# A change to a kernel

A Trainium2 kernel in raw Bass. Each change is traced through the code before it is run; then its result is given, and at the end why.

## The inputs

From the reference program:

~~~python
kernel_name = 'mk_vit_tower_cls_d1_tok_img1024_r4_c936fc'
~~~

The reference program's inputs, by name, type and shape:

~~~text
x: float32 [16, 3, 112, 112]
cls_tok: float32 [1, 1, 256]
L0_tok_W: float32 [256, 768]
L0_tok_b: float32 [256]
L0_attn_Wqkv: float32 [768, 256]
L0_attn_bqkv: float32 [768]
L0_attn_Wo: float32 [256, 256]
L0_attn_bo: float32 [256]
L0_ffn_w1: float32 [1024, 256]
L0_ffn_b1: float32 [1024]
L0_ffn_w2: float32 [256, 1024]
L0_ffn_b2: float32 [256]
~~~

## The kernel

This version passes the check below. Parts that the changes do not touch are left out, as marked.

~~~python
from contextlib import ExitStack
import concourse.bass as bass
from concourse import mybir
ALU = mybir.AluOpType
ACT = mybir.ActivationFunctionType
AX_X = mybir.AxisListType.X
F32 = mybir.dt.float32
F32R = mybir.dt.float32r
F16 = mybir.dt.float16
F8 = mybir.dt.float8e4
P = 128
IMAGES, TOKENS, D = 16, 50, 256
PATCHES = TOKENS - 1
TILE = 2 * TOKENS
TILES = IMAGES * TOKENS // TILE
PATCH_DIM = 768
KP = PATCH_DIM // P
KD = D // P
HEADS, HD = 16, 16
CHUNK = 3 * HD
QKV = HEADS * CHUNK
QUADS, QTOK = 4, 25
ROWS = QTOK * HEADS
# ... lines 24 to 27 left out
EXACT = 3
FF = 4 * D
KF = FF // P
EPS = 1e-5
SCALE = float(HD) ** -0.5
# ... lines 33 to 39 stand in the diff
    return (PB[b][1] - PB[b][0]) * P
def cols_of(b):
    return (PB[b][1] - PB[b][0]) * 2 * PATCHES
def piece(b, c):
    return slice(*CHUNKS[b][c])
def build(nc, xt0, xt1, xt2, wt, wqkvt, wot, w1t, w2t, columns, bqkv_rows, bo_rows, b2_rows, identity, v_rows, out):
    xt = [xt0, xt1, xt2]
    with ExitStack() as ctx:
        def sb(name, shape, dt=F32):
            return ctx.enter_context(nc.sbuf_tensor(name, shape, dt))
        def sem(name):
            return ctx.enter_context(nc.semaphore(name))
        def halves(name, shape):
            return sb(name + "_hi", shape, F32R), sb(name + "_lo", shape, F32R)
        x0_sb = sb("x0_sb", [P, KP, cols_of(0)])
        x1_sb = sb("x1_sb", [P, KP, cols_of(1)])
        x2_sb = sb("x2_sb", [P, KP, cols_of(2)])
        x_sb = [x0_sb, x1_sb, x2_sb]
        w_sb = sb("w_sb", [P, KP, D])
        wqkv_sb = sb("wqkv_sb", [P, KD, QKV])
# ... lines 60 to 65 stand in the diff
        cols = sb("cols", [P, 2 * KD + KF])
        tok_col, cls_col, b1_col = cols[:, 0:KD], cols[:, KD:2 * KD], cols[:, 2 * KD:]
        ident = sb("ident", [P, P])[:, :]
        bqkv_sb = sb("bqkv_sb", [P, QKV])
        bo_sb = sb("bo_sb", [P, D])
        b2_sb = sb("b2_sb", [P, D])
        b2_q = sb("b2_q", [P, D], F16)
        minus_half = sb("minus_half", [P, 1])
# ... lines 74 to 80 stand in the diff
        h1 = h0_bo
        stats = sb("stats", [P, 2, 2, 6])
        mv = sb("mv", [P, 2, 2, 2])
        var_eps = sb("var_eps", [P, 2, 2])
        rstd = sb("rstd", [P, 2, 2])
        shift_by = sb("shift_by", [P, 2, 2])
        xn2 = sb("xn2", [P, 2, D])
        qkv_sb = sb("qkv_sb", [P, 2, QKV])
# ... lines 89 to 91 left out
        shifted = sb("shifted", [P, 2, QH // 2, 2 * TOKENS])
        probs = sb("probs", [P, 2, QH // 2, P])
        probsT = sb("probsT", [P, 2, QH, TOKENS])
        att = sb("att", [P, 2, HEADS, 32])
        rsum = sb("rsum", [P, 2, HEADS])
# ... lines 97 to 104 stand in the diff
        psum = ctx.enter_context(nc.psum_tensor("psum", [P, 8, 512], F32))
        p_scores = psum[:, 0:2, :].rearrange("p b (g s) -> p b g s", s=SLOT)
        p_slots = psum[:, 0:2, :].rearrange("p b (g s) -> p (b g) s", s=SLOT)
        p_probsT = psum[:, 2:4, :]
        p_turn2 = psum[:, 3, 0:KD * P]
        p_att = psum[:, 4, :]
        p_wide = psum[:, 5:7, :]
# ... lines 112 to 128 stand in the diff
        ident_in = sem("ident_in")
        cols_in = sem("cols_in")
        bqkv_in = sem("bqkv_in")
        bo_in = sem("bo_in")
        b2_in = sem("b2_in")
        v_stored = sem("v_stored")
        v_in = [sem(f"v_in{s}") for s in range(2)]
# ... lines 136 to 142 stand in the diff
        pe_att_even = sem("pe_att_even")
        pe_att = sem("pe_att")
        pe_valsT = sem("pe_valsT")
        pe_proj = sem("pe_proj")
        pe_turn2 = sem("pe_turn2")
        pe_ff1 = sem("pe_ff1")
        pe_ff2 = sem("pe_ff2")
        dve_init = sem("dve_init")
# ... lines 151 to 159 stand in the diff
        qT_done = sem("qT_done")
        kT_done = sem("kT_done")
        max_done = sem("max_done")
        shifted_done = sem("shifted_done")
        att_turned = sem("att_turned")
        rsum_done = sem("rsum_done")
        valsT_done = sem("valsT_done")
        h1_done = sem("h1_done")
# ... lines 168 to 174 stand in the diff
        w2q_done = sem("w2q_done")
        hf_done = sem("hf_done")
        h0_done = sem("h0_done")
        probs_done = sem("probs_done")
        probsT_done = sem("probsT_done")
        xn2_done = sem("xn2_done")
        xn2T_hi_done = sem("xn2T_hi_done")
        hq_done = sem("hq_done")
        pool_init = sem("pool_init")
        zeros_done = sem("zeros_done")
        pads_done = sem("pads_done")
        w1_lo_done = sem("w1_lo_done")
        eps1_done = sem("eps1_done")
        rstd1_done = sem("rstd1_done")
        h0bo_done = sem("h0bo_done")
        vals_done = sem("vals_done")
        eps2_done = sem("eps2_done")
        rstd2_done = sem("rstd2_done")
# ... lines 193 to 201 stand in the diff
        def v_keys(s):
            rows = v_rows[s].rearrange("j n w -> (j n w)").rearrange("(u q e) -> q u e", q=2 * TOKENS, e=CHUNK)
            return rows[:, :, 2 * HD:]
        def by_quads(x, t):
            return x[:, :, t].rearrange("p k (j n) -> p k j n", j=QUADS)
        block = ctx.enter_context(nc.Block())
        @block.sync
        def _(sp):
            def load_w(c):
                kc = piece(0, c)
                sp.dma_start(w_sb[:, kc, :], wt[:, kc, :]).then_inc(w_in[c], 16)
# ... lines 213 to 222 stand in the diff
            sp.dma_start(bo_sb[:, :], bo_rows).then_inc(bo_in, 16)
            for c in range(len(CHUNKS[2])):
                load_x(2, c)
            sp.dma_start(wo_sb[:, :, :], wot).then_inc(wo_in, 16)
            sp.dma_start(b2_sb[:, :], b2_rows).then_inc(b2_in, 16)
            sp.dma_start(w1_sb[:, :, :], w1t).then_inc(w1_in, 16)
            sp.wait_ge(pool_init, 4)
            for t in range(TILES):
                s = t % 2
                sp.wait_ge(qkv_done, t + 1)
                if t >= 2:
                    sp.wait_ge(v_in[s], 16 * (t // 2))
                for j in range(QUADS):
                    sp.dma_start(v_rows[s, j], qkv_sb[32 * j:32 * j + QTOK, s]).then_inc(v_stored, 16)
                sp.wait_ge(v_stored, 16 * QUADS * (t + 1))
                if t >= 2:
                    sp.wait_ge(pe_att, t - 1)
                sp.dma_start(v_sb[LEAD:LEAD + 2 * TOKENS, s, :, 0:HD], v_keys(s)).then_inc(v_in[s], 16)
                if t == 1:
                    sp.dma_start(w2_sb[:, :, :], w2t).then_inc(w2_in, 16)
            for t in range(TILES):
                sp.wait_ge(out_done, t + 1)
                for j in range(QUADS):
                    first = t * TILE + j * QTOK
                    sp.dma_start(out[first:first + QTOK, :],
                                 out_sb[32 * j:32 * j + QTOK, t % 4]).then_inc(out_stored[t % 4], 16)
            for stored in out_stored:
                sp.wait_ge(stored, 16 * QUADS * (TILES // 4))
        @block.tensor
        def _(pe):
            def product(dst, lhsT, rhs, first, last):
                pe.matmul(dst, lhsT[0], rhs[0], start=first, stop=False)
                pe.matmul(dst, lhsT[0], rhs[1], start=False, stop=False)
                return pe.matmul(dst, lhsT[1], rhs[0], start=False, stop=last)
            def keep_busy(n, bank):
                for _ in range(n):
                    pe.matmul(psum[:, bank, 0:IDLE_N].rearrange("p (r n) -> p r n", n=P), idle_in[:, :],
                              idle_in[:, :].unsqueeze(1).to_broadcast([P, IDLE_N // P, P]), start=True, stop=True)
            def patch(b, m, ks):
                n = cols_of(b)
                dst = psum[:, patch_bank(b, m), 0:n]
                for k in ks:
                    c = [a for a, z in CHUNKS[b]].index(k) if k in [a for a, z in CHUNKS[b]] else None
                    if c is not None:
                        pe.wait_ge(x_in[b][c], 16)
# ... lines 268 to 296 stand in the diff
                    pe.wait_ge(probsT_done, 3)
                    pe.wait_ge(h0_done, t)
                else:
                    pe.wait_ge(probsT_done, 2 * (t - 3) + 1)
# ... lines 301 to 334 stand in the diff
                pe.wait_ge(kT_done, t + 1)
                if t == 0:
                    pe.wait_ge(dve_init, 1)
                else:
                    pe.wait_ge(shifted_done, 2 * t)
                for g in range(QH):
                    for j in range(QUADS):
                        a, b = j % 2, j // 2
                        last = pe.matmul(p_scores[64 * a:64 * a + TOKENS, b, g, 0:TOKENS],
                                         qT[32 * j:32 * j + HD, t % 2, TOKENS * g:TOKENS * (g + 1)],
                                         kT[32 * j:32 * j + HD, t % 2, LEAD + TOKENS * g:LEAD + TOKENS * (g + 1)],
                                         start=True, stop=True)
                last.then_inc(pe_scores, 1)
# ... lines 348 to 357 stand in the diff
                        pe.wait_ge(xn2T_done, t - 2)
                if t >= 1:
                    pe.wait_ge(probsT_done, 2 * t - 1 + b)
                for i in range(QH // 2):
                    last = pe.transpose(p_probsT[:, b, i * P:(i + 1) * P], probs[:, b, i, :], ident)
                last.then_inc(pe_probsT, 1)
            def attend(t, odd):
                if odd:
                    pe.wait_ge(pe_att_even, t + 1)
                else:
                    pe.wait_ge(v_in[t % 2], 16 * (t // 2 + 1))
                    pe.wait_ge(probsT_done, 2 * t + 2)
                    if t == 0:
                        pe.wait_ge(hf_done, KD + 1)
                        pe.wait_ge(pool_init, 4)
# ... lines 373 to 375 left out
                for i in range(QH // 2):
                    for j in range(QUADS):
                        g = 2 * i + odd
                        last = pe.matmul(p_att[32 * j:32 * j + 32, TOKENS * g:TOKENS * (g + 1)],
                                         v_sb[rows, t % 2, QH // 2 * j + i, :],
                                         probsT[rows, j // 2, 2 * i + j % 2, :], start=True, stop=True)
                last.then_inc(pe_att if odd else pe_att_even, 1)
# ... lines 383 to 394 stand in the diff
                last.then_inc(pe_valsT, 1)
            def project(t):
                if t == 0:
                    pe.wait_ge(wo_in, 16)
                pe.wait_ge(valsT_done, t + 1)
                for k in range(KD):
                    last = pe.matmul(p_proj, valsT[:, t % 2, k].rearrange("p j n -> p (j n)"), wo_sb[:, k, :],
                                     start=(k == 0), stop=(k == KD - 1))
                last.then_inc(pe_proj, 1)
# ... lines 404 to 413 stand in the diff
            def ff1(n, iteration):
# ... lines 415 to 436 stand in the diff
                return psum[:, t % 2, 0:D]
            def ff2(t, iteration):
                if t == 0:
                    pe.wait_ge(w2q_done, 1)
                pe.wait_ge(hq_done, KF * (batch_of(FB, t) + 1))
                pe.wait_ge(shifted_done, min(2 * TILES, 2 * iteration + 2))
                if t >= 2:
                    pe.wait_ge(ff16_done, t - 1)
                for k in range(KF):
                    last = pe.matmul(p_ff2(t), hq[:, k, t].rearrange("p j n -> p (j n)"), w2_q[:, k, :], start=(k == 0), stop=(k == KF - 1))
# ... lines 447 to 461 stand in the diff
            qkv(1, 1)
            scores(0)
            for a, z in CHUNKS[1][1:]:
                for m in range(KD):
                    patch(1, m, range(a, z))
# ... lines 467 to 491 stand in the diff
                    qkv(i + 1, 0)
                    if i >= 3:
# ... lines 494 to 506 stand in the diff
                if i + 1 == TILES:
                    ff2(0, i)
# ... lines 509 to 532 stand in the diff
            dve.memset(idle_in[:, :].bitcast(F32), 0.0).then_inc(idle_ready, 1)
            dve.memset(psum[:, 0:2, :].rearrange("p b n -> p (b n)"), 0.0).then_inc(dve_init, 1)
# ... lines 535 to 544 stand in the diff
                dve.bn_stats(stats[:, 0, t % 2], h0[:, t % 2]).then_inc(stats1_done, 1)
            def gather1(t):
                dve.wait_ge(stats1_done, t + 1)
                if t >= 2:
                    dve.wait_ge(rstd1_done, t - 1)
                dve.bn_aggr(mv[:, 0, t % 2], stats[:, 0, t % 2]).then_inc(mv1_done, 1)
            def scale_qkv(t):
# ... lines 552 to 558 left out
                dve.scalar_tensor_tensor(qkv_sb[:, t % 2].rearrange("p (n c) -> p n c", n=2),
                                         p_wide[:, :, 0:QKV // 2], rstd[:, 0, t % 2:t % 2 + 1],
                                         bqkv_sb[:, :].rearrange("p (n c) -> p n c", n=2),
                                         ALU.mult, ALU.add).then_inc(qkv_done, 1)
            def turn_q(t):
                dve.wait_ge(qkv_done, t + 1)
# ... lines 565 to 581 left out
            def shift(t, b):
# ... lines 583 to 588 left out
                dve.tensor_tensor(shifted[:, b].rearrange("p i (g s) -> p (i g) s", s=TOKENS),
                                  p_scores[:, b, :, 0:TOKENS], m, ALU.subtract).then_inc(shifted_done, 1)
# ... lines 591 to 598 left out
            def add_attention(t):
                dve.wait_ge(pe_proj, t + 1)
                dve.wait_ge(h0bo_done, t + 1)
                dve.tensor_tensor(h1[:, t], p_proj, h0_bo[:, t], ALU.add).then_inc(h1_done, 1)
            def measure2(t):
                dve.wait_ge(h1_done, t + 1)
                dve.bn_stats(stats[:, 1, t % 2], h1[:, t]).then_inc(stats2_done, 1)
            def gather2(t):
                dve.wait_ge(stats2_done, t + 1)
                if t >= 2:
# ... lines 609 to 617 stand in the diff
                    dve.wait_ge(b2q_done, 1)
                if t >= 2:
                    dve.wait_ge(out_done, t - 1)
                dve.tensor_tensor(ff16[:, t % 2], psum[:, t % 2, 0:D], b2_q[:, :],
                                  ALU.add).then_inc(ff16_done, 1)
# ... lines 623 to 629 stand in the diff
            gather1(1)
            scale_qkv(0)
            dve.wait_ge(pool_init, 3)
            turn_q(0)
            turn_k(0)
            scale_qkv(1)
            maxima(0)
            shift(0, 0)
            shift(0, 1)
            turn_q(1)
            turn_k(1)
            low_w1(0)
# ... lines 642 to 648 stand in the diff
            gather1(2)
            low_w1(1)
            scale_qkv(2)
            turn_q(2)
            turn_k(2)
            measure1(3)
            gather1(3)
# ... lines 656 to 662 stand in the diff
                    invert(i - 1)
                    if i + 2 < TILES:
                        measure1(i + 2)
                        gather1(i + 2)
                maxima(i)
# ... lines 668 to 674 left out
                    turn_q(i + 1)
                    turn_k(i + 1)
                if i == 2:
                    measure1(i + 2)
                    gather1(i + 2)
# ... lines 680 to 686 stand in the diff
            invert(TILES - 1)
            round_out(1)
# ... lines 689 to 696 stand in the diff
            def high(dst, src):
                return act.activation(dst, src, ACT.Copy)
            def embed(b, m):
                act.wait_ge(pe_patch, KD * b + m + 1)
                if b == 0 and m == 0:
                    act.wait_ge(cols_in, 16)
                if m == 0:
                    act.wait_ge(pads_done, b + 1)
                images = hf[b][:, m].rearrange("p (i s) -> p i s", s=2 * 32)
                patches = psum[:, patch_bank(b, m), 0:cols_of(b)].rearrange("p (i s) -> p i s", s=PATCHES)
# ... lines 707 to 716 stand in the diff
                    act.wait_ge(stats1_done, t - 1)
                    act.wait_ge(h0bo_done, t - 1)
                act.activation(h0[:, t % 2], p_h0(t), ACT.Copy).then_inc(h0_done, 1)
            def normalise2(t):
# ... lines 721 to 732 left out
            def copy_probs(t, b):
# ... lines 734 to 737 left out
                act.activation(probsT[:, b], p_probsT[:, b, :].rearrange("p (g s) -> p g s", s=SLOT)[:, :, 0:TOKENS],
                               ACT.Copy).then_inc(probsT_done, 1)
            def copy_vals(t):
                act.wait_ge(pe_valsT, t + 1)
                if t >= 2:
                    act.wait_ge(pe_proj, t - 1)
                turned = p_valsT.rearrange("p (k j n) -> p (k j) n", k=KD, n=32)[:, :, 0:QTOK]
                act.activation(valsT[:, t % 2].rearrange("p k j n -> p (k j) n")[:, :, 0:QTOK], turned,
                               ACT.Copy).then_inc(valsT_done, 1)
# ... lines 747 to 756 stand in the diff
                act.wait_ge(pe_ff1, n + 1)
                if n == 0:
                    act.wait_ge(pool_init, 5)
                act.activation(hq[:, m, a:b].rearrange("p t j n -> p (t j) n")[:, :, 0:QTOK],
# ... lines 761 to 773 stand in the diff
            embed(1, 1)
            copy_probs(0, 0)
            copy_probs(0, 1)
            act.wait_ge(w1_in, 16)
            high(w1_h[0][:, 0], w1_sb[:, 0]).then_inc(w1_hi_done, 1)
# ... lines 779 to 796 stand in the diff
                if i >= 3:
                    copy_vals(i - 1)
                exponentials(i, 0)
                exponentials(i, 1)
                copy_probs(i, 0)
# ... lines 802 to 822 stand in the diff
            for n in range(16, 24):
                relu(n)
        @block.gpsimd
        def _(pool):
            pool.memset(minus_half[:, :], -0.5)
            pool.memset(mean_by[:, :], 1.0 / D).then_inc(pool_init, 1)
            def fill_hf(b):
                pool.memset(hf[b], 0.0).then_inc(zeros_done, 1)
                if b == 0:
                    pool.wait_ge(cols_in, 16)
                pool.wait_ge(zeros_done, b + 1)
                for k in range(KD):
                    first = hf[b][:, k].rearrange("p (i s) -> p i s", s=2 * 32)[:, :, 0]
                    cls = pool.tensor_copy(first, cls_col[:, k:k + 1].to_broadcast([P, columns_of(b) // 64]))
                cls.then_inc(pads_done, 1)
            pool.memset(v_sb[:, :, :, :], 0.0).then_inc(pool_init, 1)
            pool.memset(kT[:, :, 0:LEAD], 0.0)
            pool.memset(probs[:, :, :, :], 0.0).then_inc(pool_init, 1)
# ... lines 841 to 843 left out
            fill_hf(2)
            pool.wait_ge(pool_init, 2)
            pool.memset(v_sb[:, :, :, HD:HD + 1], 1.0).then_inc(pool_init, 1)
            def low(dst, src, hi):
# ... lines 848 to 854 stand in the diff
                pool.tensor_scalar(var_eps[:, norm, s], mv[:, norm, t % 2, 1:2], EPS, 0.0,
                                   ALU.add, ALU.add).then_inc(eps_done, 1)
                pool.wait_ge(eps_done, t + 1)
                pool.tensor_tensor(rstd[:, norm, s], var_eps[:, norm, s], minus_half[:, :],
# ... lines 859 to 861 left out
                pool.wait_ge(rstd_done, t + 1)
                pool.tensor_scalar(shift_by[:, norm, s], mv[:, norm, t % 2, 0:1], rstd[:, norm, s], -1.0,
                                   ALU.mult, ALU.mult).then_inc(shift_done, 1)
            def norm1(t):
# ... lines 866 to 877 stand in the diff
                scale_of(1, t, mv2_done, eps2_done, rstd2_done, shift2_done)
            def add_bo(t):
                if t == 0:
                    pool.wait_ge(bo_in, 16)
                pool.wait_ge(h0_done, t + 1)
                pool.tensor_tensor(h0_bo[:, t], h0[:, t % 2], bo_sb[:, :], ALU.add).then_inc(h0bo_done, 1)
# ... lines 884 to 889 left out
            def finish(t):
# ... lines 891 to 893 left out
                pool.tensor_tensor(out_sb[:, t % 4], ff16[:, t % 2], h1[:, t], ALU.add).then_inc(out_done, 1)
# ... lines 895 to 898 left out
            for k in range(KD):
                low_wqkv(k)
            pool.memset(hq[:, :, :, :, :].rearrange("p m t j n -> p (m t j n)").bitcast(F32), 0.0).then_inc(pool_init, 1)
            for i in range(TILES):
# ... lines 903 to 916 stand in the diff
            finish(1)
            norm2(TILES - 1)
            for t in range(2, TILES):
                finish(t)
def kernel(x, cls_tok, L0_tok_W, L0_tok_b, L0_attn_Wqkv, L0_attn_bqkv, L0_attn_Wo, L0_attn_bo,
# ... lines 922 to 933 left out
    patches = (np.asarray(x).reshape(IMAGES, 3, side, 16, side, 16).transpose(1, 3, 5, 0, 2, 4)
               .reshape(KP, P, IMAGES * PATCHES).transpose(1, 0, 2))
    arrays = {f"xt{b}": np.ascontiguousarray(patches[:, :, 2 * PATCHES * s:2 * PATCHES * e])
              for b, (s, e) in enumerate(PB)}
    arrays.update({
        "wt": blocks(np.asarray(L0_tok_W).T),
        "wqkvt": blocks(np.asarray(L0_attn_Wqkv).T),
# ... lines 941 to 952 left out
    v_rows = nc.dram_tensor("v_rows", (2, QUADS, QTOK, QKV), F32, kind="Internal").ap()
    out = nc.dram_tensor("out_0", (IMAGES * TOKENS, D), F32, kind="ExternalOutput").ap()
    build(nc, *args, v_rows, out)
    r = run(nc, [{f"in_{n}": a for n, a in arrays.items()}], core_ids=[0])
    return r.results[0]["out_0"].reshape(IMAGES, TOKENS, D)
~~~

## The check

Each version is built for the chip and then run in the instruction-level simulator with its race detector on. The run must end, and the outputs must be finite and agree with the reference within bounds. A version can fail by a data race, a semaphore race, a deadlock, NaN or inf, wrong values, a read of memory that it has not written, or a refusal by the build. The simulator fills memory that was never written with NaN and refuses most reads of bytes that still belong to an earlier tile.

## Change 1, to the kernel above

~~~diff
--- before.py
+++ after.py
@@ -33,7 +33,8 @@
 CHUNKS = [[(0, 2), (2, 4), (4, 5), (5, 6)], [(0, 2), (2, 4), (4, 6)], [(0, 2), (2, 4), (4, 6)]]
 CHUNKS_BEFORE = [0, 4, 7]
 PB = [(0, 2), (2, 5), (5, 8)]
-FB = [(0, 3), (3, 6), (6, 8)]
+FB = [(0, 2), (2, 5), (5, 8)]
+EXACT_FF = 0
 def batch_of(batches, t):
     return [n for n, (a, b) in enumerate(batches) if a <= t < b][0]
 def columns_of(b):
@@ -60,6 +61,7 @@
         w1_sb = sb("w1_sb", [P, KD, FF])
         w2_sb = sb("w2_sb", [P, KF, D])
         wo_sb = sb("wo_sb", [P, KD, D])
+        wqkv_c = sb("wqkv_c", [P, KD, QKV])
         wqkv_h = halves("wqkv", [P, KD, QKV])
         w1_h = halves("w1", [P, KD, FF])
         w2_q = sb("w2_q", [P, KF, D], F8)
@@ -74,7 +76,6 @@
         idle_in = sb("idle_in", [P, P], F32R)
         mean_by = sb("mean_by", [P, P])
         hf = [sb(f"hf{b}", [P, KD, columns_of(b)])[:, :, :] for b in range(3)]
-        hfc = [sb(f"hfc{b}", [P, KD, columns_of(b)])[:, :, :] for b in range(3)]
         hf_h = [None, halves("hf1", [P, KD, columns_of(1)]), halves("hf2", [P, KD, columns_of(2)])]
         h0 = sb("h0", [P, 2, D])
         h0_bo = sb("h0_bo", [P, TILES, D])
@@ -97,8 +98,8 @@
         rmax = sb("rmax", [P, 2, QH])
         vals = sb("vals", [P, 2, HEADS, HD])
         valsT = sb("valsT", [P, 2, KD, QUADS, 32])
-        xn2T_h = halves("xn2T", [P, KD, FB[-1][0], TILE])
-        xn2T_last = sb("xn2T_last", [P, KD, TILES - FB[-1][0], TILE])
+        xn2T = sb("xn2T", [P, KD, FB[EXACT_FF][1], TILE])
+        xn2T_h = halves("xn2T", [P, KD, TILES - FB[EXACT_FF][1], TILE])
         hq = sb("hq", [P, KF, TILES, QUADS, 32], F8)
         out_sb = x1_sb[:, :, :].rearrange("p k n -> p (k n)")[:, 0:4 * D].rearrange("p (s d) -> p s d", s=4)
         ff16 = x2_sb[:, 0, 0:D].bitcast(F16).rearrange("p (s d) -> p s d", s=2)
@@ -112,17 +113,16 @@
         p_valsT = psum[:, 7, 0:KD * P]
         p_proj = psum[:, 7, 0:D]
         def patch_bank(b, m):
-            return ((5, 6), (4, 7), (5, 6))[b][m]
+            return ((5, 6), (4, 7), (7, 5))[b][m]
         def p_h0(t):
-            return psum[:, (7, 4, 3)[t] if t < 3 else 2, 0:D]
-        def p_mean(b):
-            return psum[:, 3 if b == 0 else 7, 0:columns_of(b)]
+            return psum[:, (2, 3, 3)[t] if t < 3 else 2, 0:D]
+        p_wmean = psum[:, 2:4, 0:QKV // 2]
         def quads(x, t, k):
             b = batch_of(PB, t)
             return x[b][:, k, P * (t - PB[b][0]):P * (t - PB[b][0] + 1)]
         x_in = [[sem(f"x{b}_in{c}") for c in range(len(CHUNKS[b]))] for b in range(3)]
         w_in = [sem(f"w_in{c}") for c in range(len(CHUNKS[0]))]
-        wqkv_in = sem("wqkv_in")
+        wqkv_in = [sem(f"wqkv_in{k}") for k in range(KD)]
         wo_in = sem("wo_in")
         w1_in = sem("w1_in")
         w2_in = sem("w2_in")
@@ -136,7 +136,7 @@
         out_stored = [sem(f"out_stored{s}") for s in range(4)]
         pe_patch = sem("pe_patch")
         pe_h0 = sem("pe_h0")
-        pe_mean = sem("pe_mean")
+        pe_wmean = sem("pe_wmean")
         pe_qkv = sem("pe_qkv")
         pe_scores = sem("pe_scores")
         pe_probsT = sem("pe_probsT")
@@ -151,9 +151,9 @@
         idle_ready = sem("idle_ready")
         b2q_done = sem("b2q_done")
         wqkv_lo_done = sem("wqkv_lo_done")
-        hfc_done = sem("hfc_done")
-        hfc_hi_done = sem("hfc_hi_done")
-        hfc_lo_done = sem("hfc_lo_done")
+        wqkv_c_done = sem("wqkv_c_done")
+        hf_hi_done = sem("hf_hi_done")
+        hf_lo_done = sem("hf_lo_done")
         stats1_done = sem("stats1_done")
         mv1_done = sem("mv1_done")
         qkv_done = sem("qkv_done")
@@ -168,7 +168,7 @@
         stats2_done = sem("stats2_done")
         mv2_done = sem("mv2_done")
         xn2T_done = sem("xn2T_done")
-        xn2T_last_done = sem("xn2T_last_done")
+        xn2T_lo_done = sem("xn2T_lo_done")
         ff16_done = sem("ff16_done")
         wqkv_hi_done = sem("wqkv_hi_done")
         w1_hi_done = sem("w1_hi_done")
@@ -193,9 +193,12 @@
         shift2_done = sem("shift2_done")
         out_done = sem("out_done")
         ff1_order = [(f, m) for f in range(len(FB)) for m in range(KF)]
-        ff1_at = {5: [0, 1], 6: [3, 4], 7: [6, 7]}
-        ff1_mid = {5: [2], 6: [5]}
+        ff1_at = {4: [0, 1], 5: [3, 4], 6: [6, 7], 7: [8, 9]}
+        ff1_mid = {4: [2], 5: [5], 6: []}
         ff1_bank = [0, 1, 0, 0, 1, 0, 0, 1] + [n % 2 for n in range(8, KF * len(FB))]
+        def xn2T_out(t):
+            n = FB[EXACT_FF][1]
+            return (xn2T_done, t + 1) if t < n else (xn2T_lo_done, t - n + 1)
         def ff1_drained(n):
             same = [p for p in range(n) if ff1_bank[p] == ff1_bank[n]]
             return same[-1] + 1 if same else 0
@@ -213,10 +216,11 @@
             def load_x(b, c):
                 kc = piece(b, c)
                 sp.dma_start(x_sb[b][:, kc, :], xt[b][:, kc, :]).then_inc(x_in[b][c], 16)
+            for k in range(KD):
+                sp.dma_start(wqkv_sb[:, k, :], wqkvt[:, k, :]).then_inc(wqkv_in[k], 16)
             for c in range(len(CHUNKS[0])):
                 load_w(c)
                 load_x(0, c)
-            sp.dma_start(wqkv_sb[:, :, :], wqkvt).then_inc(wqkv_in, 16)
             sp.dma_start(bqkv_sb[:, :], bqkv_rows).then_inc(bqkv_in, 16)
             for c in range(len(CHUNKS[1])):
                 load_x(1, c)
@@ -268,29 +272,30 @@
                         if b == 0:
                             pe.wait_ge(w_in[c], 16)
                     if k == 0 and b == 1:
-                        pe.wait_ge(h0_done, 2)
+                        pe.wait_ge(dve_init, 2)
                     if k == 0 and b == 2:
-                        pe.wait_ge(qkv_done, 2 + m)
+                        if m == 0:
+                            pe.wait_ge(hf_done, 2 * KD)
+                        else:
+                            pe.wait_ge(qkv_done, 4)
                     last = pe.matmul(dst, w_sb[:, k, m * P:(m + 1) * P], x_sb[b][:, k, :],
                                      start=(k == 0), stop=(k == KP - 1))
                     if k == KP - 1:
                         last.then_inc(pe_patch, 1)
-            def mean_of(b):
-                pe.wait_ge(hf_done, KD * (b + 1))
-                if b == 0:
-                    pe.wait_ge(pool_init, 1)
-                elif b == 2:
-                    pe.wait_ge(h1_done, 1)
-                for k in range(KD):
-                    last = pe.matmul(p_mean(b), mean_by[:, :], hf[b][:, k, :], start=(k == 0), stop=(k == KD - 1))
-                last.then_inc(pe_mean, 1)
+            def means_of_weights(k):
+                pe.wait_ge(wqkv_in[k], 16)
+                pe.wait_ge(pool_init, 1)
+                for n in range(2):
+                    last = pe.matmul(p_wmean[:, n], mean_by[:, :], wqkv_sb[:, k, n * QKV // 2:(n + 1) * QKV // 2],
+                                     start=(k == 0), stop=(k == KD - 1))
+                if k == KD - 1:
+                    last.then_inc(pe_wmean, 1)
             def turn_h0(t):
                 b = batch_of(PB, t)
                 pe.wait_ge(hf_done, KD * (b + 1))
-                if t == 0:
+                if t <= 1:
+                    pe.wait_ge(wqkv_c_done, KD)
                     pe.wait_ge(ident_in, 16)
-                elif t == 1:
-                    pe.wait_ge(dve_init, 2)
                 elif t == 2:
                     pe.wait_ge(probsT_done, 2)
                 elif t <= 4:
@@ -301,34 +306,30 @@
                 for k in range(KD):
                     last = pe.transpose(p_h0(t)[:, k * P:(k + 1) * P], quads(hf, t, k), ident)
                 last.then_inc(pe_h0, 1)
-            def qkv(t, n, first=0):
+            def qkv(t, n):
                 b = batch_of(PB, t)
-                if n == first:
+                if n == 0:
                     if t < EXACT:
-                        pe.wait_ge(hfc_done, KD * (b + 1))
-                        if t == 0:
-                            pe.wait_ge(wqkv_in, 16)
-                            pe.wait_ge(hf_done, KD)
+                        pe.wait_ge(hf_done, KD * (b + 1))
+                        pe.wait_ge(wqkv_c_done, KD)
                     else:
-                        pe.wait_ge(hfc_lo_done, KD * b)
+                        pe.wait_ge(hf_lo_done, KD * b)
                         pe.wait_ge(wqkv_lo_done, KD)
                     if t >= 1:
                         pe.wait_ge(qkv_done, t)
-                    if t >= 3:
+                    if t == 4:
                         pe.wait_ge(hf_done, 3 * KD)
-                if t == 2 and n == 0:
-                    pe.wait_ge(hf_done, 2 * KD + 1)
                 if t - 1 in ff1_at:
                     pe.wait_ge(hq_done, ff1_at[t - 1][n] + 1)
                 part = slice(n * QKV // 2, (n + 1) * QKV // 2)
                 for k in range(KD):
                     if t < EXACT:
-                        last = pe.matmul(p_wide[:, n, 0:QKV // 2], quads(hfc, t, k), wqkv_sb[:, k, part],
+                        last = pe.matmul(p_wide[:, n, 0:QKV // 2], quads(hf, t, k), wqkv_c[:, k, part],
                                          start=(k == 0), stop=(k == KD - 1))
                     else:
                         last = product(p_wide[:, n, 0:QKV // 2], [quads([h and h[half] for h in hf_h], t, k) for half in range(2)],
                                        [w[:, k, part] for w in wqkv_h], k == 0, k == KD - 1)
-                if n != first:
+                if n == 1:
                     last.then_inc(pe_qkv, 1)
             def scores(t):
                 pe.wait_ge(qT_done, t + 1)
@@ -348,10 +349,11 @@
             def turn_probs(t, b):
                 pe.wait_ge(probs_done, 2 * t + b + 1)
                 if b == 0:
-                    if t >= 2:
-                        pe.wait_ge(h0_done, min(TILES, t + 3))
+                    if t != 1:
+                        pe.wait_ge(h0_done, {0: 1, 2: 5, 3: 5}.get(t, min(TILES, t + 3)))
                 else:
-                    pe.wait_ge(hfc_done, KD)
+                    if t == 0:
+                        pe.wait_ge(h0_done, 2)
                     if t == 1:
                         pe.wait_ge(h0_done, 3)
                     if t >= 3:
@@ -383,12 +385,10 @@
             def turn_vals(t):
                 pe.wait_ge(vals_done, t + 1)
                 if t == 0:
-                    pe.wait_ge(hfc_done, 2 * KD)
+                    pe.wait_ge(hf_done, 2 * KD + 1)
                     pe.wait_ge(pool_init, 4)
                 else:
                     pe.wait_ge(h1_done, t)
-                    if t == 1:
-                        pe.wait_ge(hfc_done, 3 * KD)
                 for k in range(KD):
                     heads = vals[:, t % 2, 8 * k:8 * k + 8, :].rearrange("p c d -> p (c d)")
                     last = pe.transpose(p_valsT[:, k * P:(k + 1) * P], heads, ident)
@@ -404,10 +404,8 @@
             def turn2(t):
                 pe.wait_ge(xn2_done, t + 1)
                 pe.wait_ge(probsT_done, 2 * min(TILES, t + 3))
-                if t > FB[-1][0]:
-                    pe.wait_ge(xn2T_last_done, t - FB[-1][0])
-                elif t >= 1:
-                    pe.wait_ge(xn2T_done, t)
+                if t >= 1:
+                    pe.wait_ge(*xn2T_out(t - 1))
                 for k in range(KD):
                     last = pe.transpose(p_turn2[:, k * P:(k + 1) * P], xn2[:, t % 2, k * P:(k + 1) * P], ident)
                 last.then_inc(pe_turn2, 1)
@@ -415,22 +413,22 @@
                 f, m = ff1_order[n]
                 a, b = FB[f]
                 if n == 0:
+                    pe.wait_ge(w1_in, 16)
+                elif n == KF:
                     pe.wait_ge(w1_lo_done, KD)
-                if f == len(FB) - 1:
-                    pe.wait_ge(xn2T_last_done, b - a)
-                else:
-                    pe.wait_ge(xn2T_done, b)
+                pe.wait_ge(*xn2T_out(b - 1))
                 pe.wait_ge(qkv_done, min(TILES, iteration + 1))
                 if ff1_drained(n):
                     pe.wait_ge(hq_done, ff1_drained(n))
                 for k in range(KD):
                     dst = p_wide[:, ff1_bank[n], 0:(b - a) * TILE]
-                    if f == len(FB) - 1:
+                    if f == EXACT_FF:
                         last = pe.matmul(dst, w1_sb[:, k, m * P:(m + 1) * P],
-                                         xn2T_last[:, k].rearrange("p t n -> p (t n)"), start=(k == 0), stop=(k == KD - 1))
+                                         xn2T[:, k].rearrange("p t n -> p (t n)"), start=(k == 0), stop=(k == KD - 1))
                     else:
+                        a0 = FB[EXACT_FF][1]
                         last = product(dst, [w[:, k, m * P:(m + 1) * P] for w in w1_h],
-                                       [x[:, k, a:b].rearrange("p t n -> p (t n)") for x in xn2T_h],
+                                       [x[:, k, a - a0:b - a0].rearrange("p t n -> p (t n)") for x in xn2T_h],
                                        k == 0, k == KD - 1)
                 last.then_inc(pe_ff1, 1)
             def p_ff2(t):
@@ -447,15 +445,16 @@
                 last.then_inc(pe_ff2, 1)
             pe.wait_ge(idle_ready, 1)
             keep_busy(12, 7)
+            for k in range(KD):
+                means_of_weights(k)
             for a, z in CHUNKS[0]:
                 for m in range(KD):
                     patch(0, m, range(a, z))
             keep_busy(8, 7)
-            mean_of(0)
             turn_h0(0)
-            turn_h0(1)
             qkv(0, 0)
             qkv(0, 1)
+            turn_h0(1)
             for m in range(KD):
                 patch(1, m, range(*CHUNKS[1][0]))
             qkv(1, 0)
@@ -467,25 +466,24 @@
             turn_probs(0, 0)
             turn_probs(0, 1)
             scores(1)
-            mean_of(1)
+            turn_h0(2)
+            patch(2, 0, range(KP))
             attend(0, 0)
             attend(0, 1)
-            turn_h0(2)
-            patch(2, 0, range(KP))
-            qkv(2, 1, 1)
-            qkv(2, 0, 1)
+            qkv(2, 0)
+            qkv(2, 1)
             turn_probs(1, 0)
             turn_probs(1, 1)
             turn_vals(0)
             turn_h0(3)
-            patch(2, 1, range(KP))
             project(0)
             attend(1, 0)
+            turn_h0(4)
             attend(1, 1)
-            turn_h0(4)
-            mean_of(2)
             for i in range(2, TILES):
                 scores(i)
+                if i == 3:
+                    turn_h0(5)
                 if i + 1 < TILES:
                     for n in ff1_at.get(i, []):
                         ff1(n, i)
@@ -494,13 +492,15 @@
                         turn_vals(i - 1)
                     qkv(i + 1, 1)
                 else:
-                    ff1(6, i)
+                    ff1(ff1_at[i][0], i)
                     turn_vals(i - 1)
-                    ff1(7, i)
+                    ff1(ff1_at[i][1], i)
                 turn_probs(i, 0)
                 turn_probs(i, 1)
                 if i == 2:
+                    patch(2, 1, range(0, KP // 2))
                     turn_vals(i - 1)
+                    patch(2, 1, range(KP // 2, KP))
                 project(i - 1)
                 for n in ff1_mid.get(i, []):
                     ff1(n, i + 1)
@@ -509,24 +509,24 @@
                 attend(i, 0)
                 turn2(i - 2)
                 attend(i, 1)
-                if i + 3 < TILES:
+                if 3 <= i < TILES - 3:
                     turn_h0(i + 3)
-            ff1(8, TILES)
-            ff1(9, TILES)
             ff1(10, TILES)
+            ff1(11, TILES)
+            ff1(12, TILES)
             turn_vals(TILES - 1)
             ff2(1, TILES)
             turn2(TILES - 2)
             project(TILES - 1)
-            for n in range(11, 16):
+            for n in range(13, 16):
                 ff1(n, TILES)
             ff2(2, TILES)
+            ff2(3, TILES)
+            ff2(4, TILES)
             turn2(TILES - 1)
-            for t in range(3, 6):
-                ff2(t, TILES)
             for n in range(16, 24):
                 ff1(n, TILES)
-            for t in range(6, TILES):
+            for t in range(5, TILES):
                 ff2(t, TILES)
         @block.vector
         def _(dve):
@@ -535,10 +535,21 @@
             dve.memset(p_att, 1.0).then_inc(dve_init, 1)
             def low(dst, src, hi):
                 return dve.tensor_tensor(dst, src, hi, ALU.subtract)
-            def centre(b):
-                dve.wait_ge(pe_mean, b + 1)
-                for m in range(KD):
-                    low(hfc[b][:, m], hf[b][:, m], p_mean(b)).then_inc(hfc_done, 1)
+            def centre_weights(k):
+                dve.wait_ge(pe_wmean, 1)
+                dve.tensor_tensor(wqkv_c[:, k].rearrange("p (n c) -> p n c", n=2),
+                                  wqkv_sb[:, k].rearrange("p (n c) -> p n c", n=2), p_wmean,
+                                  ALU.subtract).then_inc(wqkv_c_done, 1)
+            def embed(m):
+                dve.wait_ge(pe_patch, m + 1)
+                dve.wait_ge(cols_in, 16)
+                dve.wait_ge(pads_done, 1)
+                images = hf[0][:, m].rearrange("p (i s) -> p i s", s=2 * 32)
+                patches = psum[:, patch_bank(0, m), 0:cols_of(0)].rearrange("p (i s) -> p i s", s=PATCHES)
+                by = tok_col[:, m:m + 1]
+                dve.tensor_scalar(images[:, :, 1:QTOK], patches[:, :, 0:QTOK - 1], by, None, ALU.add)
+                dve.tensor_scalar(images[:, :, 32:32 + QTOK], patches[:, :, QTOK - 1:], by, None,
+                                  ALU.add).then_inc(hf_done, 1)
             def measure1(t):
                 dve.wait_ge(pe_h0, t + 1)
                 dve.wait_ge(h0_done, t + 1)
@@ -609,9 +620,10 @@
                     dve.wait_ge(shift2_done, t - 1)
                 dve.bn_aggr(mv[:, 1, t % 2], stats[:, 1, t % 2]).then_inc(mv2_done, 1)
             def low_turned2(t):
-                dve.wait_ge(xn2T_hi_done, t + 1)
-                low(by_quads(xn2T_h[1], t), p_turn2.rearrange("p (k j n) -> p k j n", k=KD, n=32)[:, :, :, 0:QTOK],
-                    by_quads(xn2T_h[0], t).bitcast(F32)).then_inc(xn2T_done, 1)
+                n = t - FB[EXACT_FF][1]
+                dve.wait_ge(xn2T_hi_done, n + 1)
+                low(by_quads(xn2T_h[1], n), p_turn2.rearrange("p (k j n) -> p k j n", k=KD, n=32)[:, :, :, 0:QTOK],
+                    by_quads(xn2T_h[0], n).bitcast(F32)).then_inc(xn2T_lo_done, 1)
             def round_out(t):
                 dve.wait_ge(pe_ff2, t + 1)
                 if t == 0:
@@ -623,7 +635,9 @@
             def low_w1(k):
                 dve.wait_ge(w1_hi_done, k + 1)
                 low(w1_h[1][:, k], w1_sb[:, k], w1_h[0][:, k].bitcast(F32)).then_inc(w1_lo_done, 1)
-            centre(0)
+            for k in range(KD):
+                centre_weights(k)
+            embed(1)
             measure1(0)
             gather1(0)
             measure1(1)
@@ -642,7 +656,6 @@
             maxima(1)
             shift(1, 0)
             shift(1, 1)
-            centre(1)
             turn_att(0)
             invert(0)
             measure1(2)
@@ -656,7 +669,6 @@
             add_attention(0)
             measure2(0)
             gather2(0)
-            centre(2)
             for i in range(2, TILES):
                 if i >= 3:
                     turn_att(i - 1)
@@ -680,7 +692,7 @@
                 add_attention(i - 1)
                 measure2(i - 1)
                 gather2(i - 1)
-                if i < 2 + FB[-1][0]:
+                if i - 2 >= FB[EXACT_FF][1]:
                     low_turned2(i - 2)
             round_out(0)
             turn_att(TILES - 1)
@@ -689,8 +701,11 @@
             add_attention(TILES - 1)
             measure2(TILES - 1)
             gather2(TILES - 1)
-            round_out(2)
-            for t in range(3, TILES):
+            low_turned2(TILES - 2)
+            for t in range(2, 5):
+                round_out(t)
+            low_turned2(TILES - 1)
+            for t in range(5, TILES):
                 round_out(t)
         @block.scalar
         def _(act):
@@ -707,10 +722,10 @@
                 act.activation(images[:, :, 1:QTOK], patches[:, :, 0:QTOK - 1], ACT.Identity, bias=tok_col[:, m:m + 1])
                 act.activation(images[:, :, 32:32 + QTOK], patches[:, :, QTOK - 1:], ACT.Identity,
                                bias=tok_col[:, m:m + 1]).then_inc(hf_done, 1)
-            def high_centred(b):
+            def high_tokens(b):
                 first = max(EXACT - PB[b][0], 0) * P
-                act.wait_ge(hfc_done, KD * (b + 1))
-                high(hf_h[b][0][:, :, first:], hfc[b][:, :, first:]).then_inc(hfc_hi_done, 1)
+                act.wait_ge(hf_done, KD * (b + 1))
+                high(hf_h[b][0][:, :, first:], hf[b][:, :, first:]).then_inc(hf_hi_done, 1)
             def keep_h0(t):
                 act.wait_ge(pe_h0, t + 1)
                 if t >= 2:
@@ -747,10 +762,11 @@
             def high_turned2(t):
                 act.wait_ge(pe_turn2, t + 1)
                 turned = p_turn2.rearrange("p (k j n) -> p k j n", k=KD, n=32)[:, :, :, 0:QTOK]
-                if t < FB[-1][0]:
-                    high(by_quads(xn2T_h[0], t), turned).then_inc(xn2T_hi_done, 1)
+                n = t - FB[EXACT_FF][1]
+                if n < 0:
+                    act.activation(by_quads(xn2T, t), turned, ACT.Copy).then_inc(xn2T_done, 1)
                 else:
-                    act.activation(by_quads(xn2T_last, t - FB[-1][0]), turned, ACT.Copy).then_inc(xn2T_last_done, 1)
+                    high(by_quads(xn2T_h[0], n), turned).then_inc(xn2T_hi_done, 1)
             def relu(n):
                 f, m = ff1_order[n]
                 a, b = FB[f]
@@ -761,13 +777,12 @@
                                p_wide[:, ff1_bank[n], 0:(b - a) * TILE].rearrange("p (q n) -> p q n", n=QTOK), ACT.Relu, bias=b1_col[:, m:m + 1], saturate=False).then_inc(hq_done, 1)
             act.dma_start(cols[:, :], columns).then_inc(cols_in, 16)
             act.dma_start(ident, identity).then_inc(ident_in, 16)
-            for m in range(KD):
-                embed(0, m)
+            embed(0, 0)
             keep_h0(0)
             keep_h0(1)
-            act.wait_ge(wqkv_in, 16)
+            act.wait_ge(wqkv_c_done, KD)
             for k in range(KD):
-                high(wqkv_h[0][:, k], wqkv_sb[:, k]).then_inc(wqkv_hi_done, 1)
+                high(wqkv_h[0][:, k], wqkv_c[:, k]).then_inc(wqkv_hi_done, 1)
             exponentials(0, 0)
             exponentials(0, 1)
             embed(1, 0)
@@ -779,18 +794,20 @@
             exponentials(1, 0)
             exponentials(1, 1)
             keep_h0(2)
-            high_centred(1)
+            high_tokens(1)
             embed(2, 0)
             high(w1_h[0][:, 1], w1_sb[:, 1]).then_inc(w1_hi_done, 1)
             copy_probs(1, 0)
             copy_probs(1, 1)
             copy_vals(0)
             keep_h0(3)
-            embed(2, 1)
             act.wait_ge(b2_in, 16)
             act.activation(b2_q[:, :], b2_sb[:, :], ACT.Copy).then_inc(b2q_done, 1)
             keep_h0(4)
             for i in range(2, TILES):
+                if i == 3:
+                    keep_h0(5)
+                    high_tokens(2)
                 normalise2(i - 2)
                 for n in ff1_at.get(i, []):
                     relu(n)
@@ -802,21 +819,21 @@
                 copy_probs(i, 1)
                 if i == 2:
                     copy_vals(i - 1)
-                    high_centred(2)
+                    embed(2, 1)
                 for n in ff1_mid.get(i, []):
                     relu(n)
                 high_turned2(i - 2)
-                if i + 3 < TILES:
+                if 3 <= i < TILES - 3:
                     keep_h0(i + 3)
                 if i == 3:
                     act.wait_ge(w2_in, 16)
                     act.activation(w2_q[:, :, :], w2_sb[:, :, :], ACT.Copy, saturate=False).then_inc(w2q_done, 1)
-            for n in range(8, 11):
+            for n in range(10, 13):
                 relu(n)
             normalise2(TILES - 2)
             copy_vals(TILES - 1)
             high_turned2(TILES - 2)
-            for n in range(11, 16):
+            for n in range(13, 16):
                 relu(n)
             normalise2(TILES - 1)
             high_turned2(TILES - 1)
@@ -848,7 +865,7 @@
                 return pool.tensor_tensor(dst, src, hi, ALU.subtract)
             def low_wqkv(k):
                 pool.wait_ge(wqkv_hi_done, k + 1)
-                low(wqkv_h[1][:, k], wqkv_sb[:, k], wqkv_h[0][:, k].bitcast(F32)).then_inc(wqkv_lo_done, 1)
+                low(wqkv_h[1][:, k], wqkv_c[:, k], wqkv_h[0][:, k].bitcast(F32)).then_inc(wqkv_lo_done, 1)
             def scale_of(norm, t, mv_done, eps_done, rstd_done, shift_done):
                 s = slice(t % 2, t % 2 + 1)
                 pool.wait_ge(mv_done, t + 1)
@@ -866,12 +883,12 @@
                 if t >= 2:
                     pool.wait_ge(qkv_done, t - 1)
                 scale_of(0, t, mv1_done, eps1_done, rstd1_done, None)
-            def low_centred(b):
+            def low_tokens(b):
                 first = max(EXACT - PB[b][0], 0) * P
-                pool.wait_ge(hfc_hi_done, b)
+                pool.wait_ge(hf_hi_done, b)
                 for m in range(KD):
-                    low(hf_h[b][1][:, m, first:], hfc[b][:, m, first:],
-                        hf_h[b][0][:, m, first:].bitcast(F32)).then_inc(hfc_lo_done, 1)
+                    low(hf_h[b][1][:, m, first:], hf[b][:, m, first:],
+                        hf_h[b][0][:, m, first:].bitcast(F32)).then_inc(hf_lo_done, 1)
             def norm2(t):
                 if t >= 2:
                     pool.wait_ge(xn2_done, t - 1)
@@ -903,14 +920,14 @@
                 if i == 0:
                     norm1(2)
                     add_bo(2)
-                    low_centred(1)
+                    low_tokens(1)
                 else:
                     divide(i - 1)
                     if i + 2 < TILES:
                         norm1(i + 2)
                         add_bo(i + 2)
                     if i == 3:
-                        low_centred(2)
+                        low_tokens(2)
                     norm2(i - 1)
             divide(TILES - 1)
             finish(0)
~~~

### Trace

1. The hunks in order.
- FB becomes (0,2),(2,5),(5,8); EXACT_FF = 0.
- SBUF gains `wqkv_c`, loses `hfc`; `xn2T_last` gives way to fp32 `xn2T` (2 tiles), and `xn2T_h` covers the other 6.
- PSUM: patch banks for b=2 become (7,5); `p_h0` uses 2,3,3,2; `p_wmean` uses banks 2 and 3.
- Semaphores: `wqkv_in` is a list; `pe_wmean`, `wqkv_c_done`, `hf_hi_done`, `hf_lo_done`, `xn2T_lo_done` are new; `pe_mean`, the `hfc` ones and `xn2T_last_done` go.
- `ff1_at`, `ff1_mid` and `xn2T_out(t)` are set; the wqkv loads go first.
- PE: `patch`, `means_of_weights`, `turn_h0`, `qkv`, `turn_probs`, `turn_vals`, `turn2`, `ff1` and the issue order change.
- DVE: `centre_weights`, `embed(m)`, `low_turned2` and the tail change.
- ACT: `high_tokens`, `high_turned2`, `embed(0, 1)` removed, `keep_h0(5)` moved.
- Pool: `low_wqkv` reads `wqkv_c`; `low_tokens` replaces `low_centred`.

2. Space and names. `hfc` took 2*1024*4 = 8192 B per partition; `wqkv_c` takes 2*768*4 = 6144 B. The xn2T family was 9600 + 1600 B and stays 1600 + 9600 B. The names "xn2T", "xn2T_hi" and "xn2T_lo" differ. Growth is negative.

3. Algebra. Is centring the weights the same as centring the tokens? The mean of x times the column sum of W equals x times the column mean of W, and `mean_by` holds 1/D, so x(W − colmean) gives the same product. Each bank gets 384 fp32 columns, with `start` at k=0 in each bank.

4. Start of banks 2 and 3. PE writes `p_wmean`; DVE reads it after `pe_wmean` 1. `turn_h0(0)` and `turn_h0(1)` overwrite after `wqkv_c_done` 2. `wqkv_sb` is covered because PE waited on `wqkv_in[k]` before the increment DVE waits for.

5. `hf_done` now comes from ACT (`embed(0, 0)`) and DVE (`embed(1)`). Can a wait for 2 be met by the wrong pair? ACT's next increment, `embed(1, 0)`, needs `pe_patch` 3, which PE reaches only after passing its own wait for 2 in `turn_h0(0)`. No wait asks for 1, so the count needs both. The DVE `tensor_scalar` reads one PSUM tensor and a [P,1] scalar: legal, with `cols_in` and `pads_done` waited.

6. Bank 7: `patch(2, 0)` waits `hf_done` 4, so `embed(1, 1)` has read it; `turn_vals(0)` waits 5, so `embed(2, 0)` has. Bank 4: `patch(1, 0)` waits `dve_init` 2; `attend(0, 0)` waits `hf_done` 3. Bank 5: `patch(2, 1)` waits `qkv_done` 4; `qkv(4, 0)` waits `hf_done` 6, which is `embed(2, 1)`.

7. Bank 2 at i=3. `turn_h0(5)` is issued after `scores(3)`, then `turn_probs(3, 0)` overwrites the bank with only `h0_done` 5, while `keep_h0(5)` makes it 6. Is the read unprotected? `turn_probs(3, 0)` also waits `probs_done` 7, from `exponentials(3, 0)`, which ACT issues after `keep_h0(5)`. The Trainium skill's PSUM page calls the ScalarE queue strict FIFO, and the kernel already counts only the second of two ACT writes in `embed`. This order probably holds; the body of `exponentials` is left out. It is a lesser risk.

8. Tokens. `hf_lo_done` reaches 2 after `low_tokens(1)` and 4 after `low_tokens(2)`; `qkv(3)` and `qkv(4)` ask for 2, `qkv(5)` onward asks for 4. ACT's `high_tokens(2)` at i=3 waits `hf_done` 6, met by `embed(2, 1)` at i=2.

9. Feed-forward counts. `ff1(0, 4)` waits `xn2T_out(1)` = `(xn2T_done, 2)`. `ff1(8, 7)` waits `xn2T_out(4)` = `(xn2T_lo_done, 3)`, provided by `low_turned2` for tiles 2, 3, 4. The relus run in order 0..23, matching `ff1`: 0,1,2 at i=4; 3,4,5 at i=5; 6,7; 8,9; then 10 to 12, 13 to 15, 16 to 23.

10. Producers of `xn2T_done`. Before, `low_turned2(t)` raised it for t = 0..5, total 6. Now `low_turned2` ends in `.then_inc(xn2T_lo_done, 1)`, and `high_turned2` raises it only under `if n < 0`, with n = t − 2, so for t = 0 and 1. The total is 2 for the whole run.

11. Consumers of `xn2T_done`. `turn2` and `ff1` go through `xn2T_out`. `turn_probs(t, 1)` does not. Its hunk ends at the context line `if t >= 3:`, and the next printed line, outside any hunk, remains `pe.wait_ge(xn2T_done, t - 2)`. By trip:
- t=3 asks for 1: `high_turned2(0)` at i=2 gives it.
- t=4 asks for 2: `high_turned2(1)` at i=3 gives it.
- t=5 asks for 3: nothing raises it past 2.
- t=6 and t=7 would ask for 4 and 5.

12. Can something unseen supply the third increment? The old maximum demand was 5 at t=7 and the old total 6 from `low_turned2`; every place that writes xn2T is printed. No other printed line increments `xn2T_done`, and nothing suggests a left-out one.

13. Effect at i=5. PE passes `scores(5)`, `ff1(3)`, `ff1(4)`, `qkv(6, ...)` and `turn_probs(5, 0)`, then stops at `turn_probs(5, 1)`. ACT waits in `copy_probs(5, 1)` for `pe_probsT`. DVE can go no further than its next PE-fed step, such as `add_attention(4)`, since `project(4)` is behind the stopped PE. SP's final `out_done` waits never finish.

14. Tail, briefly. `round_out(2..4)` needs `out_done` 1..3 from `finish(0..2)`; `turn2(7)` needs `xn2T_lo_done` 5 from `low_turned2(6)`. These would close if reached.

15. Weighing. The stale wait in `turn_probs(5, 1)` is unmet on every schedule: threshold 3, ceiling 2. The bank 2 order of step 7 is met earlier but looks closed by ACT order. The forecast is a hang in iteration 5.

Verdict before the run: it deadlocks (chance of passing: 3 in 100).

### Result

The version deadlocked.

~~~text
DeadlockException: Deadlock detected!
simulate(): machine quiescent with 8 timeline(s) still parked — deadlock:
  Core 0: PE is stuck at I-945 (EventSemaphore, just before kernel.py:364): xn2T_done (Sem164) is 2 and must be >= 3. Everything found on this core that adds to it has run; ACT I-1916 (Activation, kernel.py:767) is the last in program order.
  Core 0: SP is stuck at I-135 (EventSemaphore, just before kernel.py:240): qkv_done (Sem153) is 7 and must be >= 8. DVE I-1724 (TensorScalarPtr, kernel.py:570) would add 1, but comes 16 instructions after I-1698, where DVE is stuck.
  Core 0: PL is stuck at I-2199 (TensorScalarPtr, kernel.py:872): mv2_done (Sem163) is 4 and must be >= 5. DVE I-1704 (BNStatsAggregate, kernel.py:621) would add 1, but comes 4 instructions after I-1698, where DVE is stuck; 3 more instructions would add to it.
  Core 0: DVE is stuck at I-1698 (EventSemaphore, just before kernel.py:613): pe_proj (Sem140) is 4 and must be >= 5. PE I-952 (Matmult, kernel.py:401) would add 1, but comes 6 instructions after I-945, where PE is stuck; 3 more instructions would add to it.
  Core 0: ACT is stuck at I-1974 (EventSemaphore, just before kernel.py:753): pe_probsT (Sem136) is 11 and must be >= 12. PE I-949 (Matmult, kernel.py:364) would add 1, but comes 4 instructions after I-945, where PE is stuck; 4 more instructions would add to it.
~~~

## Trying a fix

Step 11 of the trace found this: PE parks at `xn2T_done` 2 of 3, the wait of `turn_probs(5, 1)`. The repair can name the semaphore of tile t - 3, which `xn2T_out` selects, and bank 3 stays guarded; the other printed consumers already use it.

~~~diff
--- before.py
+++ after.py
@@ -358,5 +358,5 @@
                         pe.wait_ge(h0_done, 3)
                     if t >= 3:
-                        pe.wait_ge(xn2T_done, t - 2)
+                        pe.wait_ge(*xn2T_out(t - 3))
                 if t >= 1:
                     pe.wait_ge(probsT_done, 2 * t - 1 + b)
~~~

For t=3 and 4 the wait stays `xn2T_done` 1 and 2. For t=5, 6 and 7 it becomes `xn2T_lo_done` 1, 2 and 3, raised by `low_turned2(2)` to `low_turned2(4)` one iteration earlier, after both engines read bank 3. No space or count changes. The tail counts close too: `turn2(7)` asks for 5 and `ff1(16)` for 6. What remains is a fault in the part never reached, such as the tail's order or accuracy; a pass is likely. Chance of passing: 88 in 100.

The patched version passed the check.

The run confirms that the patched version ends, including the tail that the failing run never reached, with outputs within bounds; it was not run on a chip. The patch cures the fault: bank 3 is still guarded, now by the semaphore that `low_turned2` raises for the later tiles. It adds no more order than needed and gives up no part of the change.

## Why change 1 failed

The rule comes from the code and the message: a wait above the total that a semaphore ever reaches never passes. Before the change, `low_turned2` raised `xn2T_done` for all six tiles 0 to 5, so every threshold of `turn_probs` was covered. A chip would hang too (not run): the Trainium skill's page on debugging hangs lists unsatisfiable semaphore waits as a cause.

The trace in hindsight. The forecast was right, by the right cause. Steps 10 and 11 decided it: the ceiling of `xn2T_done` against the demand in `turn_probs(5, 1)`. Step 13's chain matches the parked PE, ACT and DVE.

Step 12 is false in "The old maximum demand was 5 at t=7". That is the maximum of `turn_probs` only; the old `turn2(6)` and `ff1` for batch (3, 6) asked 6, still within the old total of 6.

The message settles step 12's doubt about an unseen increment: there is none. Step 7's bank 2 order leaned on the left-out body of `exponentials`. The patched version keeps those lines and passed, which clears them in the simulator only. It also bears out step 14: the tail closes once it is reached.

To carry over. When a change splits one semaphore's increments over two semaphores, list every wait on the old name, including those just outside the edited hunks, and compare its largest threshold with the new total.
